# A change to a kernel

A Trainium2 kernel in raw Bass. Each change is traced through the code before it is run; then its result is given, and at the end why.

## The inputs

From the reference program:

~~~python
kernel_name = 'mk_adaln_ffn_d1_seqx_r4_f74301'
_drawn_inputs = setup_inputs
def setup_inputs(seed: int=0):
    np.random.seed(seed)
    _w = jnp.asarray
    def _rec_inputs():
        import jax
        import jax.numpy as jnp
        _rk = jax.random.key(seed)
        x = -1.394e-06 + 0.9999 * jax.random.normal(jax.random.fold_in(_rk, 1), (16, 256, 512), jnp.float32)
        _lenS = 256 - jax.random.randint(jax.random.fold_in(_rk, 7), (16,), 0, max(1, 256 // 4) + 1, jnp.int32)
        _lenS2 = 256 - jax.random.randint(jax.random.fold_in(_rk, 8), (16,), 0, max(1, 256 // 4) + 1, jnp.int32)
        cond_2048 = -0.00499425 + 1.0058 * jax.random.normal(jax.random.fold_in(_rk, 11), (16, 512), jnp.float32)
        return (x, cond_2048)
    x, cond_2048 = _rec_inputs()
    def _L0_cond_setup():
        import jax, jax.numpy as jnp
        import numpy as np
        B, T, D = (16, 128, 512)
        key = jax.random.key(seed)
        k0, k1, k2, k3 = jax.random.split(key, 4)
        scale = 1.0 / np.sqrt(D)
        return {'initial_state': jax.random.normal(k0, (B, D), jnp.float32), 'inputs': jax.random.normal(k1, (B, T, D), jnp.float32), 'W_ih': jax.random.normal(k2, (D, 3 * D), jnp.float32) * scale, 'W_hh': jax.random.normal(k3, (D, 3 * D), jnp.float32) * scale, 'b_ih': jnp.zeros((3 * D,), jnp.float32), 'b_hh': jnp.zeros((3 * D,), jnp.float32)}
    _L0_cond_all = _L0_cond_setup()
    _L0_cond_in = {k: v for k, v in _L0_cond_all.items() if k in ('W_ih', 'W_hh', 'b_ih', 'b_hh')}
    del _L0_cond_all
    def _L0_ffn_setup():
        import jax, jax.numpy as jnp
        import numpy as np
        IN_F, OUT_F = (512, 512)
        N_EXPERTS, RANK, TOP_K = (8, 128, 2)
        key = jax.random.key(seed)
        k_x, k_r, k_a, k_b = jax.random.split(key, 4)
        hidden_states = jax.random.normal(k_x, (4, 1024, IN_F), dtype=jnp.float32)
        router_w = jax.random.normal(k_r, (IN_F, N_EXPERTS), dtype=jnp.float32) * IN_F ** (-0.5)
        Wa = jax.random.normal(k_a, (N_EXPERTS, IN_F, RANK), dtype=jnp.float32) * IN_F ** (-0.5)
        Wb = jax.random.normal(k_b, (N_EXPERTS, RANK, OUT_F), dtype=jnp.float32) * RANK ** (-0.5)
        return {'hidden_states': hidden_states, 'router_w': router_w, 'Wa': Wa, 'Wb': Wb}
    _L0_ffn_all = _L0_ffn_setup()
    _L0_ffn_in = {k: v for k, v in _L0_ffn_all.items() if k in ('router_w', 'Wa', 'Wb')}
    del _L0_ffn_all
    return {'x': x, 'cond_2048': cond_2048, 'L0_cond_W_ih': _L0_cond_in['W_ih'], 'L0_cond_W_hh': _L0_cond_in['W_hh'], 'L0_cond_b_ih': _L0_cond_in['b_ih'], 'L0_cond_b_hh': _L0_cond_in['b_hh'], 'L0_ffn_router_w': _L0_ffn_in['router_w'], 'L0_ffn_Wa': _L0_ffn_in['Wa'], 'L0_ffn_Wb': _L0_ffn_in['Wb']}
def setup_inputs(seed=0):
    import zlib
    import numpy as np
    out = dict(_drawn_inputs(seed))
    spreads = {'L0_cond_b_ih': (0.0, 0.1), 'L0_cond_b_hh': (0.0, 0.1)}
    factors = {}
    for name, (base, spread) in spreads.items():
        noise = np.random.default_rng([zlib.crc32(name.encode()), seed]).standard_normal(out[name].shape)
        drawn = base * np.exp(spread * noise) if base else spread * noise
        out[name] = jnp.asarray(drawn.astype(out[name].dtype))
    for name, factor in factors.items():
        out[name] = (out[name] * factor).astype(out[name].dtype)
    return out
~~~

## The kernel

This version passes the check below. Lines that stand in the diff are not repeated here, as marked.

~~~python
from contextlib import ExitStack
import concourse.bass as bass
from concourse import mybir
F32 = mybir.dt.float32
F16 = mybir.dt.float16
BF16 = mybir.dt.bfloat16
U32 = mybir.dt.uint32
ALU = mybir.AluOpType
ACT = mybir.ActivationFunctionType
P = 128
PART_SCALE = 128.0
PROD_SCALE = PART_SCALE * PART_SCALE
TERMS = ((0, 0), (0, 1), (1, 0))
NORM_FLOOR = 1e-12
def wait(eng, sem, value):
    if isinstance(value, int) and value <= 0:
        return
    eng.wait_ge(sem, value)
def gru_moe_kernel(nc, x, cond, W_ih, W_hh, b_ih, b_hh, router_w, Wa, Wb, out):
    B, T, D = x.shape
    NE, _, R = Wa.shape
    K = D // P
    S = P // B
    NB = T // S
# ... lines 25 to 30 stand in the diff
            return ctx.enter_context(nc.sbuf_tensor(name, shape, dt))
        def ps(name, shape):
            return ctx.enter_context(nc.psum_tensor(name, shape, F32))
        def sem(name):
            return ctx.enter_context(nc.semaphore(name))
        whh32 = sb("whh32", [P, K, 3, K, P])
        wih32 = sb("wih32", [P, K, 3, K, P])
        wa32 = wih32[:, :, :, :, :].rearrange("p k g j c -> p (k g j c)")[:, 0:K * NE * R].rearrange(
            "p (k e r) -> p k e r", k=K, e=NE)
        wb32 = whh32[:, :, :, :, :].rearrange("p k g j c -> p (k g j c)")[:, 0:NE * D].rearrange(
            "p (e n) -> p e n", e=NE)
        rw32 = sb("rw32", [P, K, NE])
        whh = sb("whh", [P, 2, K, K, G], F16)
        wih = sb("wih", [P, 2, K, K, G], F16)
# ... lines 45 to 62 stand in the diff
        omz = sb("omz", [P, P])
        rhn = sb("rhn", [P, P])
# ... lines 65 to 70 stand in the diff
        sq2 = sb("sq2", [P, 2 * P])
        sqs = sb("sqs", [P, P])
        logit = sb("logit", [P, NE])
        ssum = sb("ssum", [P, 1])
        norm = sb("norm", [P, 1])
        normf = sb("normf", [P, 1])
        rnorm = sb("rnorm", [P, 1])
        top = sb("top", [P, 8])
        top_at = sb("top_at", [P, 8], U32)
        top_no = sb("top_no", [P, 8])
        gap = sb("gap", [P, 2])
        wt = sb("wt", [P, 2])
        wts = sb("wts", [P, 2])
        pick = sb("pick", [P, 2, NE])
        comb = sb("comb", [P, NE])
        y = sb("y", [P, 2, 2, P], F16)
        xres = sb("xres", [P, D])
# ... lines 88 to 109 stand in the diff
        xpart_done = sem("xpart_done")
        gates_done = sem("gates_done")
        rz_ready = sem("rz_ready")
        omz_ready = sem("omz_ready")
        rhn_ready = sem("rhn_ready")
        npre_ready = sem("npre_ready")
        n_ready = sem("n_ready")
        z_turned = sem("z_turned")
        v_ready = sem("v_ready")
        u_ready = sem("u_ready")
        u_turned = sem("u_turned")
        hhi_ready = sem("hhi_ready")
        h_ready = sem("h_ready")
        hlo_ready = sem("hlo_ready")
        hfhi_ready = sem("hfhi_ready")
        hflo_ready = sem("hflo_ready")
        sq_step = sem("sq_step")
        logits_done = sem("logits_done")
        ssum_done = sem("ssum_done")
        router_read = sem("router_read")
        top_step = sem("top_step")
        norm_ready = sem("norm_ready")
        rnorm_step = sem("rnorm_step")
        wt_ready = sem("wt_ready")
        comb_step = sem("comb_step")
        y_done = sem("y_done")
        yhi_ready = sem("yhi_ready")
        ylo_ready = sem("ylo_ready")
        o_done = sem("o_done")
# ... lines 139 to 171 stand in the diff
            def store(f):
# ... lines 173 to 195 stand in the diff
                store(i - 1)
            load_x(0, NB)
            load_residual(NB - 2)
            store(NB - 2)
            load_residual(NB - 1)
            store(NB - 1)
# ... lines 202 to 217 stand in the diff
                wait(pool, h_ready, (f + 1) * S + 1)
                h = hist[:, :, :, :].rearrange("p k s b -> p (k s b)")
                nc.gpsimd.tensor_tensor(sq[:, :], h, h, ALU.mult).then_inc(sq_step, 1)
                wait(pool, sq_step, f * SQ_STEPS + 1)
                nc.gpsimd.tensor_tensor(sq2[:, :], sq[:, 0:2 * P], sq[:, 2 * P:4 * P], ALU.add).then_inc(sq_step, 1)
                wait(pool, sq_step, f * SQ_STEPS + 2)
                wait(pool, ssum_done, f)
                nc.gpsimd.tensor_tensor(sqs[:, :], sq2[:, 0:P], sq2[:, P:2 * P], ALU.add).then_inc(sq_step, 1)
            def root(f):
                wait(pool, router_read, 2 * (f + 1))
                nc.gpsimd.tensor_tensor(norm[:, :], ssum[:, :], half_pow[:, :], ALU.pow).then_inc(norm_ready, 1)
            with pool.Fori(1, NB + 1) as i:
                square(i - 1)
# ... lines 231 to 242 stand in the diff
                wait(act, gates_done, n + 1)
                nc.scalar.activation(rz[:, :], g[:, P:3 * P], ACT.Sigmoid, scale=1 / PROD_SCALE).then_inc(rz_ready, 1)
                wait(act, rz_ready, n + 1)
                nc.scalar.activation(omz[:, :], rz[:, P:2 * P], ACT.Copy, scale=-PART_SCALE,
                                     bias=PART_SCALE).then_inc(omz_ready, 1)
                wait(act, npre_ready, n + 1)
                nc.scalar.activation(nn[:, :], npre[:, :], ACT.Tanh, scale=1 / PROD_SCALE).then_inc(n_ready, 1)
            def split_states(f):
                wait(act, h_ready, (f + 1) * S + 1)
                wait(act, y_done, f * NE)
                nc.scalar.activation(hf[:, 0, :, :], hist[:, :, :, :].rearrange("p k s b -> p k (s b)"),
                                     ACT.Copy).then_inc(hfhi_ready, 1)
            def split_y(m, e):
                wait(act, y_done, m + 1)
                wait(act, o_done, m - 1 if e else m)
                nc.scalar.activation(y[:, e % 2, 0, :], ybank[e % 2][:, 0:P], ACT.Copy,
                                     scale=1 / PART_SCALE).then_inc(yhi_ready, 1)
            def weigh(f):
                wait(act, rnorm_step, (f + 1) * RN_STEPS)
                wait(act, top_step, (f + 1) * TOP_STEPS)
                nc.scalar.activation(wt[:, :], gap[:, :], ACT.Sigmoid, scale=rnorm[:, :]).then_inc(wt_ready, 1)
            def block_of(i, gru=True, ffn=True):
                for s in range(S):
                    if s == 0 and ffn:
                        split_states(i - 1)
                    if gru:
                        gru_step(i * S + s, s)
                        if s == 5:
                            split_x(i + 1)
                    if not ffn:
                        split_weights(N_GRU_SPLITS + s)
                        if s == 7:
                            split_weights(N_GRU_SPLITS + 8)
                    if ffn:
                        if s <= 6:
                            split_y((i - 1) * NE + s, s)
                        if s == 1:
                            weigh(i - 1)
# ... lines 281 to 288 stand in the diff
                split_weights(n)
            block_of(0, ffn=False)
            with act.Fori(1, NB) as i:
                block_of(i)
# ... lines 293 to 302 stand in the diff
                q, q1 = s % 2, (s + 1) % 2
                wait(dve, rz_ready, n + 1)
# ... lines 305 to 319 stand in the diff
                    wait(dve, hfhi_ready, i)
                    wait(dve, hflo_ready, i)
                    wait(dve, sq_step, (i - 1) * SQ_STEPS + 1)
                nc.vector.tensor_tensor(hist[:, :, s, :], uTq, v[:, :, :], ALU.add).then_inc(h_ready, 1)
                wait(dve, h_ready, n + 2)
                wait(dve, hhi_ready, n + 2)
                nc.vector.tensor_tensor(st[:, q1, 1, :, B * q1:B * q1 + B], hist[:, :, s, :],
                                        st[:, q1, 0, :, B * q1:B * q1 + B], ALU.subtract).then_inc(hlo_ready, 1)
            def split_states(f):
                wait(dve, hfhi_ready, f + 1)
                nc.vector.tensor_tensor(hf[:, 1, :, :], hist[:, :, :, :].rearrange("p k s b -> p k (s b)"),
                                        hf[:, 0, :, :], ALU.subtract).then_inc(hflo_ready, 1)
            def split_y(m, e):
                wait(dve, yhi_ready, m + 1)
                nc.vector.scalar_tensor_tensor(out=y[:, e % 2, 1, :], in0=ybank[e % 2][:, 0:P],
                                               scalar=1 / PART_SCALE, in1=y[:, e % 2, 0, :],
                                               op0=ALU.mult, op1=ALU.subtract).then_inc(ylo_ready, 1)
            def rank_experts(f):
                wait(dve, logits_done, f + 1)
                wait(dve, ssum_done, f + 1)
                nc.vector.tensor_copy(logit[:, :], rbank[:, 0:NE]).then_inc(router_read, 1)
                wait(dve, router_read, 2 * f + 1)
                nc.vector.tensor_copy(ssum[:, :], rbank[:, NE:NE + 1]).then_inc(router_read, 1)
                nc.vector.max(top[:, :], logit[:, :]).then_inc(top_step, 1)
                t0 = f * TOP_STEPS
                wait(dve, top_step, t0 + 1)
                nc.vector.tensor_tensor(gap[:, 0:1], top[:, 0:1], top[:, 1:2], ALU.subtract).then_inc(top_step, 1)
                nc.vector.tensor_tensor(gap[:, 1:2], top[:, 1:2], top[:, 0:1], ALU.subtract).then_inc(top_step, 1)
                nc.vector.max_index(top_at[:, :], top[:, :], logit[:, :]).then_inc(top_step, 1)
                wait(dve, top_step, t0 + 4)
                nc.vector.tensor_copy(top_no[:, :], top_at[:, :]).then_inc(top_step, 1)
            def invert_norm(f):
                r0 = f * RN_STEPS
                wait(dve, norm_ready, f + 1)
                nc.vector.tensor_scalar(normf[:, :], norm[:, :], NORM_FLOOR * PART_SCALE, PART_SCALE,
                                        ALU.max, ALU.mult).then_inc(rnorm_step, 1)
                wait(dve, rnorm_step, r0 + 1)
                nc.vector.reciprocal(rnorm[:, :], normf[:, :]).then_inc(rnorm_step, 1)
            def combine(f):
                c0 = f * COMB_STEPS
                wait(dve, wt_ready, f + 1)
                nc.vector.tensor_scalar(wts[:, :], wt[:, :], 1 / PROD_SCALE, None, ALU.mult).then_inc(comb_step, 1)
                wait(dve, top_step, (f + 1) * TOP_STEPS)
                wait(dve, comb_step, c0 + 1)
                for t in range(2):
                    nc.vector.tensor_scalar(pick[:, t, :], expert_no[:, :], top_no[:, t:t + 1], wts[:, t:t + 1],
                                            ALU.is_equal, ALU.mult).then_inc(comb_step, 1)
                wait(dve, comb_step, c0 + 3)
# ... lines 368 to 374 stand in the diff
                    wait(dve, xres_loaded, 16 * (f + 1))
                if e == NE - 1:
                    wait(dve, out_sent, 16 * f)
                wait(dve, acc_done, m)
                nc.vector.scalar_tensor_tensor(out=(outb if e == NE - 1 else acc)[:, :], in0=bank[:, :],
                                               scalar=comb[:, e:e + 1], in1=(xres if e == 0 else acc)[:, :],
                                               op0=ALU.mult, op1=ALU.add).then_inc(acc_done, 1)
            def block_of(i, gru=True, ffn=True):
                f = i - 1
                for s in range(S):
                    if s == 0 and ffn:
# ... lines 386 to 391 stand in the diff
                        split_weights(N_GRU_SPLITS + s)
                        if s == 7:
                            split_weights(N_GRU_SPLITS + 8)
                    if ffn:
                        if s <= 6:
                            split_y(f * NE + s, s)
                        if s == 6:
                            split_y(f * NE + 7, 7)
                        if s == 0:
                            rank_experts(f)
                        if s == 1:
                            invert_norm(f)
                            combine(f)
                        if s >= 1:
# ... lines 406 to 431 stand in the diff
            split_x(0)
            for n in range(N_GRU_SPLITS):
                split_weights(n)
            block_of(0, ffn=False)
            with dve.Fori(1, NB) as i:
                block_of(i)
# ... lines 438 to 463 stand in the diff
                    mm.then_inc(xpart_done, 1)
            def state_part(n, s):
                g = gates[s // 2 % 2]
                for ph, pw in TERMS:
                    if pw == 0:
                        wait(pe, (hhi_ready, hlo_ready)[ph], n + 1)
                    for k in range(K):
                        for j in range(K):
                            mm = nc.tensor.matmul(g[32 * j:32 * j + 32, P:4 * P], st[:, s % 2, ph, k, :],
                                                  whh[:, pw, k, j, :], start=False, stop=True,
                                                  skip_group_check=True)
                mm.then_inc(gates_done, 1)
# ... lines 476 to 482 stand in the diff
                        mm = nc.tensor.matmul(rbank[:, 0:NE], hf[:, ph, k, :], rw[:, pw, k, :], start=(n == 0),
                                              stop=(n == 3 * K - 1), skip_group_check=True)
                        n += 1
                mm.then_inc(logits_done, 1)
            def sum_squares(f):
                wait(pe, sq_step, (f + 1) * SQ_STEPS)
                nc.tensor.matmul(rbank[:, NE:NE + 1], sqs[:, :], ones[:, :], start=False, stop=True,
                                 skip_group_check=True).then_inc(ssum_done, 1)
            def expert_down(f, e):
                m = f * NE + e
                wait(pe, ylo_ready, m - 1 if e else m)
                n = 0
                for k in range(K):
                    for ph, pw in TERMS:
                        mm = nc.tensor.matmul(ybank[e % 2][:, 0:P], wa[:, pw, k, e, :], hf[:, ph, k, :],
                                              start=(n == 0), stop=(n == 3 * K - 1))
                        n += 1
# ... lines 500 to 508 stand in the diff
                mm.then_inc(o_done, 1)
            def block_of(i, gru=True, ffn=True):
                f = i - 1
                for s in range(S):
                    n = i * S + s
                    if gru:
                        state_part(n, s)
                    if ffn:
                        if s == 0:
                            logits(f)
                        if s <= 6:
                            expert_down(f, s)
                        if s == 6:
                            expert_down(f, 7)
# ... lines 523 to 536 stand in the diff
                        if 1 <= s <= 6:
                            expert_up(f, s - 1)
# ... lines 539 to 554 stand in the diff
                block_of(i)
            block_of(NB, gru=False)
_INS = ['x', 'cond_2048', 'L0_cond_W_ih', 'L0_cond_W_hh', 'L0_cond_b_ih', 'L0_cond_b_hh', 'L0_ffn_router_w',
        'L0_ffn_Wa', 'L0_ffn_Wb']
def kernel(**inputs):
    import numpy as np
    import concourse.bacc as bacc
    from concourse.bass_utils import run_bass_kernel_spmd
    nc = bacc.Bacc("TRN2", target_bir_lowering=False, num_devices=1)
    arrays, args = {}, []
    for name in _INS:
        a = np.ascontiguousarray(inputs[name])
        arrays[f"in_{name}"] = a
        args.append(nc.dram_tensor(f"in_{name}", a.shape, mybir.dt.from_np(a.dtype), kind="ExternalInput").ap())
    shape = inputs['x'].shape
    args.append(nc.dram_tensor("out_0", shape, F32, kind="ExternalOutput").ap())
    gru_moe_kernel(nc, *args)
    return run_bass_kernel_spmd(nc, [arrays], core_ids=[0]).results[0]["out_0"]
~~~

## The check

Each version is built for the chip and then run in the instruction-level simulator with its race detector on. The run must end, and the outputs must be finite and agree with the reference within bounds. A version can fail by a data race, a semaphore race, a deadlock, NaN or inf, wrong values, a read of memory that it has not written, or a refusal by the build. The simulator fills memory that was never written with NaN and refuses most reads of bytes that still belong to an earlier tile.

## Change 1, to the kernel above

~~~diff
--- before.py
+++ after.py
@@ -25,6 +25,7 @@
     G = 3 * P
     assert B * 2 == 32 and R == P and D == K * P and K == 4 and NE == S == 8
     x_blocks = x.rearrange("b (n t) d -> n t b d", t=S)
+    x_parts = x.rearrange("b (n r q) (j c) -> n j q b r c", q=2, r=S // 2, j=K)
     out_blocks = out.rearrange("b (n t) d -> n t b d", t=S)
     with ExitStack() as ctx:
         def sb(name, shape, dt=F32):
@@ -45,18 +46,19 @@
         wa = sb("wa", [P, 2, K, NE, R], F16)
         wb = sb("wb", [P, 2, NE, D], F16)
         rw = sb("rw", [P, 2, K, NE], F16)
-        bias32 = sb("bias32", [2, K, 4, P])
-        bias_rest = sb("bias_rest", [2, K * 4 * P])
-        bias_part = sb("bias_part", [2, K * 4 * P], BF16)
-        bias_rows = sb("bias_rows", [P, K, 4 * P], BF16)
-        bias_ones = sb("bias_ones", [P, 32], BF16)
-        ident = sb("ident", [P, P])
+        bias32 = sb("bias32", [2 * K * 4, P])
+        bias_rest = sb("bias_rest", [2 * K * 4, 2, P])
+        bias_part = sb("bias_part", [2 * K * 4, 3, P], BF16)
+        bias_rows = sb("bias_rows", [P, 4 * P], BF16)
+        bias_sel = sb("bias_sel", [P, K, 32], BF16)
         ones = sb("ones", [P, 1])
         half_pow = sb("half_pow", [P, 1])
         expert_no = sb("expert_no", [P, NE])
-        cond_sb = sb("cond_sb", [B, D])
-        xin = sb("xin", [P, D])
-        xp = sb("xp", [P, 2, K, P], F16)
+        cond_sb = sb("cond_sb", [P, P])
+        cond_t = sb("cond_t", [P, K, 32])
+        xin = sb("xin", [P, S // 2, P])
+        xt = sb("xt", [P, S // 2, K, 32])
+        xp = sb("xp", [P, 2, S // 2, K, 32], F16)
         st = sb("st", [P, 2, 2, K, 32], F16)
         hist = sb("hist", [P, K, S, B])
         rz = sb("rz", [P, 2 * P])
@@ -65,6 +67,8 @@
         npre = sb("npre", [P, P])
         nn = sb("nn", [P, P])
         u = sb("u", [P, P])
+        zt = sb("zt", [P, K, 32])
+        ut = sb("ut", [P, K, 32])
         v = sb("v", [P, K, B])
         hf = sb("hf", [P, 2, K, P], F16)
         sq = sb("sq", [P, K * P])
@@ -88,22 +92,21 @@
         acc = sb("acc", [P, D])
         outb = sb("outb", [P, D])
         gates = [ps(f"gates{i}", [P, 4 * P]) for i in range(2)]
-        turned = ps("turned", [P, 4 * P])
-        xturn = ps("xturn", [P, 4 * P])
         ybank = [ps(f"ybank{i}", [P, 4 * P]) for i in range(2)]
-        obank = ps("obank", [P, 4 * P])
+        obank = [ps(f"obank{i}", [P, 4 * P]) for i in range(2)]
         rbank = ps("rbank", [P, 4 * P])
-        zT = turned[:, 0:P].rearrange("p (k c) -> p k c", c=32)
-        uT = turned[:, P:2 * P].rearrange("p (k c) -> p k c", c=32)
-        c0T = turned[:, 0:K * B].rearrange("p (k c) -> p k c", c=B)
         consts_ready = sem("consts_ready")
-        small_loaded = sem("small_loaded")
-        whh_loaded, wih_loaded, wa_loaded, wb_loaded = (sem(f"w{n}_loaded") for n in ("hh", "ih", "a", "b"))
+        cond_loaded = sem("cond_loaded")
+        bias_loaded = sem("bias_loaded")
+        bias_placed = sem("bias_placed")
+        whh_loaded = [sem(f"whh{k}_loaded") for k in range(K)]
+        wih_loaded = [sem(f"wih{k}_loaded") for k in range(K)]
+        wa_loaded, wb_loaded, rw_loaded = sem("wa_loaded"), sem("wb_loaded"), sem("rw_loaded")
         hi_split = sem("hi_split")
         weights_split = sem("weights_split")
         bias_step = sem("bias_step")
         xin_loaded = sem("xin_loaded")
-        c0_turned = sem("c0_turned")
+        cond_turned = sem("cond_turned")
         x_turned = sem("x_turned")
         xhi_ready = sem("xhi_ready")
         xlo_ready = sem("xlo_ready")
@@ -139,33 +142,35 @@
         acc_done = sem("acc_done")
         xres_loaded = sem("xres_loaded")
         out_sent = sem("out_sent")
-        N_CONST = 7
+        N_CONST = 8
         SQ_STEPS, TOP_STEPS, RN_STEPS, COMB_STEPS = 3, 5, 2, 4
+        N_XIN = 16 * 2 * K
         SPLITS = []
         for k in range(K):
             for g in range(3):
-                SPLITS.append((whh_loaded, whh32[:, k, g, :, :],
-                               [whh[:, p, k, :, g * P:(g + 1) * P] for p in range(2)]))
-        N_HH_SPLITS = len(SPLITS)
+                r0 = (g + 1) % 3 * P
+                SPLITS.append((wih_loaded[k], 16, wih32[:, k, g, :, :],
+                               [wih[:, p, k, :, r0:r0 + P] for p in range(2)]))
+        N_IH_SPLITS = len(SPLITS)
         for k in range(K):
             for g in range(3):
-                r0 = (g + 1) % 3 * P
-                SPLITS.append((wih_loaded, wih32[:, k, g, :, :],
-                               [wih[:, p, k, :, r0:r0 + P] for p in range(2)]))
+                SPLITS.append((whh_loaded[k], 16, whh32[:, k, g, :, :],
+                               [whh[:, p, k, :, g * P:(g + 1) * P] for p in range(2)]))
         N_GRU_SPLITS = len(SPLITS)
-        SPLITS.append((small_loaded, rw32[:, :, :], [rw[:, p, :, :] for p in range(2)]))
+        SPLITS.append((rw_loaded, 16 * K * K, rw32[:, :, :], [rw[:, p, :, :] for p in range(2)]))
+        for k in range(K):
+            SPLITS.append((wa_loaded, 16 * K * K, wa32[:, k, :, :], [wa[:, p, k, :, :] for p in range(2)]))
         for e in range(0, NE, 2):
-            SPLITS.append((wb_loaded, wb32[:, e:e + 2, :], [wb[:, p, e:e + 2, :] for p in range(2)]))
-        for k in range(K):
-            SPLITS.append((wa_loaded, wa32[:, k, :, :], [wa[:, p, k, :, :] for p in range(2)]))
-        LOADED = {whh_loaded: 16, wih_loaded: 16, small_loaded: 16 * 8, wb_loaded: 16, wa_loaded: 16 * K}
-        N_SMALL = 16 * 8
+            SPLITS.append((wb_loaded, 16, wb32[:, e:e + 2, :], [wb[:, p, e:e + 2, :] for p in range(2)]))
         block = ctx.enter_context(nc.Block())
         @block.sync
         def _(sp):
             def load_x(blk, n):
                 wait(sp, x_turned, n)
-                sp.dma_start(xin[:, :], x_blocks[blk]).then_inc(xin_loaded, 16)
+                for j in range(K):
+                    for q in range(2):
+                        p0 = 32 * j + B * q
+                        sp.dma_start(xin[p0:p0 + B, :, :], x_parts[blk, j, q]).then_inc(xin_loaded, 16)
             def load_residual(f):
                 wait(sp, acc_done, f * NE)
                 sp.dma_start(xres[:, :], x_blocks[f]).then_inc(xres_loaded, 16)
@@ -173,23 +178,35 @@
                 wait(sp, acc_done, (f + 1) * NE)
                 sp.dma_start(out_blocks[f], outb[:, :]).then_inc(out_sent, 16)
             load_x(0, 0)
-            sp.dma_start(cond_sb[:, :], cond).then_inc(small_loaded, 16)
-            sp.dma_start(whh32[:, :, :, :, :].rearrange("p k g j c -> p k (g j c)"),
-                         W_hh.rearrange("(k p) n -> p k n", p=P)).then_inc(whh_loaded, 16)
-            wait(sp, consts_ready, N_CONST)
             for row, b, gs in ((0, b_ih, ((0, 1), (1, 2), (2, 0))), (1, b_hh, ((0, 1), (1, 2), (2, 3)))):
                 for g, region in gs:
-                    sp.dma_start(bias32[row:row + 1, :, region, :],
-                                 b[g * D:(g + 1) * D].rearrange("(a j c) -> a j c", a=1, c=P)
-                                 ).then_inc(small_loaded, 16)
-            sp.dma_start(rw32[:, :, :], router_w.rearrange("(k p) e -> p k e", p=P)).then_inc(small_loaded, 16)
+                    wait(sp, consts_ready, 1)
+                    r0 = row * 4 * K + region
+                    sp.dma_start(bias32[r0:r0 + 4 * (K - 1) + 1:4, :],
+                                 b[g * D:(g + 1) * D].rearrange("(j c) -> j c", c=P)).then_inc(bias_loaded, 16)
+            wait(sp, consts_ready, 2)
+            for j in range(K):
+                sp.dma_start(cond_sb[32 * j:32 * j + B, :], cond[:, j * P:(j + 1) * P]).then_inc(cond_loaded, 16)
+            wait(sp, bias_step, 5)
+            wait(sp, consts_ready, 3)
+            for n in range(3):
+                for row in range(2):
+                    r0, s0 = 2 * n + row, row * 4 * K
+                    for j in range(K):
+                        sp.dma_start(bias_rows[6 * j + r0:6 * j + r0 + 1, :], bias_part[s0 + 4 * j:s0 + 4 * j + 4, n, :]).then_inc(bias_placed, 16)
+            for k in range(K):
+                for j in range(K):
+                    d0 = j * P + k * 32
+                    sp.dma_start(rw32[32 * j:32 * j + 32, k, :], router_w[d0:d0 + 32, :]).then_inc(rw_loaded, 16)
             load_x(1, 1)
-            wait(sp, weights_split, N_HH_SPLITS)
+            wait(sp, weights_split, N_IH_SPLITS)
+            for k in range(K):
+                for j in range(K):
+                    d0 = j * P + k * 32
+                    sp.dma_start(wa32[32 * j:32 * j + 32, k, :, :],
+                                 Wa[:, d0:d0 + 32, :].rearrange("e p r -> p e r")).then_inc(wa_loaded, 16)
+            wait(sp, weights_split, N_GRU_SPLITS)
             sp.dma_start(wb32, Wb.rearrange("e r n -> r e n")).then_inc(wb_loaded, 16)
-            wait(sp, weights_split, N_GRU_SPLITS)
-            for k in range(K):
-                sp.dma_start(wa32[:, k, :, :], Wa[:, k * P:(k + 1) * P, :].rearrange("e p r -> p e r")
-                             ).then_inc(wa_loaded, 16)
             with sp.Fori(1, NB - 1) as i:
                 load_x(i + 1, i + 1)
                 load_residual(i - 1)
@@ -202,16 +219,21 @@
             wait(sp, out_sent, 16 * NB)
         @block.gpsimd
         def _(pool):
-            nc.gpsimd.memset(bias32[:, :, :, :], 0.0).then_inc(consts_ready, 1)
-            nc.gpsimd.memset(bias_rows[:, :, :], 0.0).then_inc(consts_ready, 1)
-            nc.gpsimd.memset(bias_ones[:, :], PROD_SCALE).then_inc(consts_ready, 1)
+            nc.gpsimd.memset(bias32[:, :], 0.0).then_inc(consts_ready, 1)
+            nc.gpsimd.memset(cond_sb[:, :], 0.0).then_inc(consts_ready, 1)
+            nc.gpsimd.memset(bias_rows[:, :], 0.0).then_inc(consts_ready, 1)
+            nc.gpsimd.memset(bias_sel[:, :, :], PROD_SCALE).then_inc(consts_ready, 1)
             nc.gpsimd.memset(st[:, :, :, :, :], 0.0).then_inc(consts_ready, 1)
             nc.gpsimd.memset(ones[:, :], 1.0).then_inc(consts_ready, 1)
             nc.gpsimd.memset(half_pow[:, :], 0.5).then_inc(consts_ready, 1)
-            nc.gpsimd.memset(ident[:, :], 0.0).then_inc(consts_ready, 1)
-            pool.wait_ge(consts_ready, N_CONST)
-            nc.gpsimd.affine_select(out=ident[:, :], in_=ident[:, :], compare_op=ALU.not_equal, fill=1.0,
-                                    base=0, pattern=[[-1, P]], channel_multiplier=1).then_inc(consts_ready, 1)
+            pool.wait_ge(consts_ready, 7)
+            nc.gpsimd.affine_select(out=bias_sel[:, :, :], in_=bias_sel[:, :, :], compare_op=ALU.is_ge, fill=0.0,
+                                    base=0, pattern=[[-6, K], [0, 32]], channel_multiplier=1
+                                    ).then_inc(consts_ready, 1)
+            pool.wait_ge(consts_ready, 8)
+            nc.gpsimd.affine_select(out=bias_sel[:, :, :], in_=bias_sel[:, :, :], compare_op=ALU.is_ge, fill=0.0,
+                                    base=5, pattern=[[6, K], [0, 32]], channel_multiplier=-1
+                                    ).then_inc(consts_ready, 1)
             nc.gpsimd.iota(expert_no[:, :], pattern=[[1, NE]], base=0, channel_multiplier=0,
                            allow_small_or_imprecise_dtypes=True).then_inc(consts_ready, 1)
             def square(f):
@@ -231,12 +253,16 @@
                 root(i - 1)
         @block.scalar
         def _(act):
-            act.dma_start(wih32[:, :, :, :, :].rearrange("p k g j c -> p k (g j c)"),
-                          W_ih.rearrange("(k p) n -> p k n", p=P)).then_inc(wih_loaded, 16)
+            for w32, w, loaded in ((wih32, W_ih, wih_loaded), (whh32, W_hh, whh_loaded)):
+                rows = w.rearrange("(j k c) n -> k j c n", j=K, k=K)
+                for k in range(K):
+                    act.dma_start(w32[:, k, :, :, :].rearrange("p g j c -> p (g j c)"), rows[k]
+                                  ).then_inc(loaded[k], 16)
             def split_x(n):
                 wait(act, x_turned, n + 1)
                 wait(act, xpart_done, n * S // 2)
-                nc.scalar.activation(xp[:, 0, :, :].rearrange("p k c -> p (k c)"), xturn[:, :], ACT.Copy,
+                nc.scalar.activation(xp[:, 0].rearrange("p r k c -> p (r k c)"),
+                                     xt[:, :, :, :].rearrange("p r k c -> p (r k c)"), ACT.Copy,
                                      scale=PART_SCALE).then_inc(xhi_ready, 1)
             def gru_step(n, s):
                 g = gates[s // 2 % 2]
@@ -281,8 +307,8 @@
                         if s == 6:
                             split_y((i - 1) * NE + 7, 7)
             def split_weights(n):
-                loaded, src, (hi, _) = SPLITS[n]
-                wait(act, loaded, LOADED[loaded])
+                loaded, count, src, (hi, _) = SPLITS[n]
+                wait(act, loaded, count)
                 nc.scalar.activation(hi, src, ACT.Copy, scale=PART_SCALE).then_inc(hi_split, 1)
             split_x(0)
             for n in range(N_GRU_SPLITS):
@@ -293,10 +319,17 @@
             block_of(NB, gru=False)
         @block.vector
         def _(dve):
+            def turn_x(n):
+                wait(dve, xin_loaded, N_XIN * (n + 1))
+                wait(dve, xhi_ready, n)
+                wait(dve, xlo_ready, n)
+                nc.vector.transpose(xt[:, :, :, :].rearrange("p r k c -> p (r k c)"),
+                                    xin[:, :, :].rearrange("p r c -> p (r c)")).then_inc(x_turned, 1)
             def split_x(n):
                 wait(dve, xhi_ready, n + 1)
-                nc.vector.scalar_tensor_tensor(out=xp[:, 1, :, :].rearrange("p k c -> p (k c)"), in0=xturn[:, :],
-                                               scalar=PART_SCALE, in1=xp[:, 0, :, :].rearrange("p k c -> p (k c)"),
+                nc.vector.scalar_tensor_tensor(out=xp[:, 1].rearrange("p r k c -> p (r k c)"),
+                                               in0=xt[:, :, :, :].rearrange("p r k c -> p (r k c)"),
+                                               scalar=PART_SCALE, in1=xp[:, 0].rearrange("p r k c -> p (r k c)"),
                                                op0=ALU.mult, op1=ALU.subtract).then_inc(xlo_ready, 1)
             def gru_step(n, s, i, ffn):
                 g = gates[s // 2 % 2]
@@ -305,15 +338,18 @@
                 nc.vector.tensor_tensor(rhn[:, :], rz[:, 0:P], g[:, 3 * P:4 * P], ALU.mult).then_inc(rhn_ready, 1)
                 wait(dve, rhn_ready, n + 1)
                 nc.vector.tensor_tensor(npre[:, :], rhn[:, :], g[:, 0:P], ALU.add).then_inc(npre_ready, 1)
+                nc.vector.transpose(zt[:, :, :].rearrange("p k c -> p (k c)"), rz[:, P:2 * P]).then_inc(z_turned, 1)
                 wait(dve, z_turned, n + 1)
-                nc.vector.tensor_tensor(v[:, :, :], zT[:, :, B * q:B * q + B], hist[:, :, (s - 1) % S, :],
+                nc.vector.tensor_tensor(v[:, :, :], zt[:, :, B * q:B * q + B], hist[:, :, (s - 1) % S, :],
                                         ALU.mult).then_inc(v_ready, 1)
                 wait(dve, omz_ready, n + 1)
                 wait(dve, n_ready, n + 1)
                 nc.vector.tensor_tensor(u[:, :], omz[:, :], nn[:, :], ALU.mult).then_inc(u_ready, 1)
+                wait(dve, u_ready, n + 1)
+                nc.vector.transpose(ut[:, :, :].rearrange("p k c -> p (k c)"), u[:, :]).then_inc(u_turned, 1)
                 wait(dve, v_ready, n + 1)
                 wait(dve, u_turned, n + 1)
-                uTq = uT[:, :, B * q:B * q + B]
+                uTq = ut[:, :, B * q:B * q + B]
                 nc.vector.tensor_tensor(st[:, q1, 0, :, B * q1:B * q1 + B], uTq, v[:, :, :],
                                         ALU.add).then_inc(hhi_ready, 1)
                 if s == 0 and ffn:
@@ -368,7 +404,7 @@
                 nc.vector.tensor_tensor(comb[:, :], pick[:, 0, :], pick[:, 1, :], ALU.add).then_inc(comb_step, 1)
             def add_expert(f, e):
                 m = f * NE + e
-                bank = rbank if e == NE - 1 else obank
+                bank = obank[e % 2]
                 wait(dve, o_done, m + 1)
                 if e == 0:
                     wait(dve, comb_step, (f + 1) * COMB_STEPS)
@@ -386,6 +422,8 @@
                         split_states(f)
                     if gru:
                         gru_step(i * S + s, s, i, ffn)
+                        if s == 4:
+                            turn_x(i + 1)
                         if s == 5:
                             split_x(i + 1)
                     if not ffn:
@@ -406,26 +444,32 @@
                             add_expert(f, s - 1)
                         if s == 7:
                             add_expert(f, 7)
-            dve.wait_ge(small_loaded, N_SMALL)
-            dve.wait_ge(consts_ready, N_CONST + 2)
-            rows = bias_rows[:, :, :].rearrange("p k c -> p (k c)")
-            src = bias32[:, :, :, :].rearrange("p j g c -> p (j g c)")
-            for n in range(3):
-                nc.vector.tensor_copy(bias_part[:, :], src).then_inc(bias_step, 1)
-                dve.wait_ge(bias_step, 3 * n + 1)
-                nc.vector.tensor_copy(rows[32 * n:32 * n + 2, :], bias_part[:, :]).then_inc(bias_step, 1)
-                nc.vector.tensor_tensor(bias_rest[:, :], src, bias_part[:, :], ALU.subtract).then_inc(bias_step, 1)
-                dve.wait_ge(bias_step, 3 * n + 3)
-                src = bias_rest[:, :]
-            dve.wait_ge(c0_turned, 1)
-            nc.vector.tensor_scalar(hist[:, :, S - 1, :], c0T, PART_SCALE, None, ALU.mult).then_inc(h_ready, 1)
+            dve.wait_ge(bias_loaded, 16 * 6)
+            nc.vector.tensor_copy(bias_part[:, 0, :], bias32[:, :]).then_inc(bias_step, 1)
+            dve.wait_ge(bias_step, 1)
+            nc.vector.tensor_tensor(bias_rest[:, 0, :], bias32[:, :], bias_part[:, 0, :], ALU.subtract
+                                    ).then_inc(bias_step, 1)
+            dve.wait_ge(bias_step, 2)
+            nc.vector.tensor_copy(bias_part[:, 1, :], bias_rest[:, 0, :]).then_inc(bias_step, 1)
+            dve.wait_ge(bias_step, 3)
+            nc.vector.tensor_tensor(bias_rest[:, 1, :], bias_rest[:, 0, :], bias_part[:, 1, :], ALU.subtract
+                                    ).then_inc(bias_step, 1)
+            dve.wait_ge(bias_step, 4)
+            nc.vector.tensor_copy(bias_part[:, 2, :], bias_rest[:, 1, :]).then_inc(bias_step, 1)
+            dve.wait_ge(cond_loaded, 16 * K)
+            nc.vector.transpose(cond_t[:, :, :].rearrange("p k c -> p (k c)"), cond_sb[:, :]).then_inc(cond_turned, 1)
+            dve.wait_ge(cond_turned, 1)
+            nc.vector.tensor_scalar(hist[:, :, S - 1, :], cond_t[:, :, 0:B], PART_SCALE, None, ALU.mult
+                                    ).then_inc(h_ready, 1)
             dve.wait_ge(h_ready, 1)
+            dve.wait_ge(consts_ready, 5)
             nc.vector.tensor_copy(st[:, 0, 0, :, 0:B], hist[:, :, S - 1, :]).then_inc(hhi_ready, 1)
             dve.wait_ge(hhi_ready, 1)
             nc.vector.tensor_tensor(st[:, 0, 1, :, 0:B], hist[:, :, S - 1, :], st[:, 0, 0, :, 0:B],
                                     ALU.subtract).then_inc(hlo_ready, 1)
+            turn_x(0)
             def split_weights(n):
-                _, src, (hi, lo) = SPLITS[n]
+                _, _, src, (hi, lo) = SPLITS[n]
                 wait(dve, hi_split, n + 1)
                 nc.vector.scalar_tensor_tensor(out=lo, in0=src, scalar=PART_SCALE, in1=hi, op0=ALU.mult,
                                                op1=ALU.subtract).then_inc(weights_split, 1)
@@ -438,26 +482,19 @@
             block_of(NB, gru=False)
         @block.tensor
         def _(pe):
-            def turn_x(n):
-                wait(pe, xin_loaded, 16 * (n + 1))
-                wait(pe, xlo_ready, n)
-                for k in range(K):
-                    mm = nc.tensor.transpose(xturn[:, k * P:(k + 1) * P], xin[:, k * P:(k + 1) * P], ident[:, :])
-                mm.then_inc(x_turned, 1)
             def x_half(pair, half, blk):
                 g = gates[pair % 2]
                 if half == 0:
                     if pair % (S // 2) == 0:
                         wait(pe, xhi_ready, blk + 1)
                         wait(pe, xlo_ready, blk + 1)
-                    for j in range(K):
-                        nc.tensor.matmul(g[32 * j:32 * j + 32, :], bias_ones[:, :], bias_rows[:, j, :],
-                                         start=True, stop=False, skip_group_check=True)
-                c = 32 * (pair % (S // 2))
+                    nc.tensor.matmul(g[:, :], bias_sel[:, :, :].rearrange("p j c -> p (j c)"), bias_rows[:, :],
+                                     start=True, stop=False, skip_group_check=True)
+                r = pair % (S // 2)
                 for k in range(2 * half, 2 * half + 2):
                     for ph, pw in TERMS:
                         for j in range(K):
-                            mm = nc.tensor.matmul(g[32 * j:32 * j + 32, 0:G], xp[:, ph, k, c:c + 32],
+                            mm = nc.tensor.matmul(g[32 * j:32 * j + 32, 0:G], xp[:, ph, r, k, :],
                                                   wih[:, pw, k, j, :], start=False, stop=False,
                                                   skip_group_check=True)
                 if half == 1:
@@ -476,7 +513,7 @@
             def logits(f):
                 wait(pe, hfhi_ready, f + 1)
                 wait(pe, hflo_ready, f + 1)
-                wait(pe, acc_done, f * NE)
+                wait(pe, router_read, 2 * f)
                 n = 0
                 for k in range(K):
                     for ph, pw in TERMS:
@@ -500,9 +537,9 @@
                 mm.then_inc(y_done, 1)
             def expert_up(f, e):
                 m = f * NE + e
-                bank = rbank if e == NE - 1 else obank
+                bank = obank[e % 2]
                 wait(pe, ylo_ready, m + 1)
-                wait(pe, acc_done, m - 1 if e == NE - 1 else m)
+                wait(pe, acc_done, m - 1 if e else m)
                 for n, (ph, pw) in enumerate(TERMS):
                     mm = nc.tensor.matmul(bank[:, :], y[:, e % 2, ph, :], wb[:, pw, e, :], start=(n == 0),
                                           stop=(n == 2))
@@ -523,14 +560,7 @@
                         if s == 7:
                             expert_up(f, 6)
                     if gru:
-                        wait(pe, rz_ready, n + 1)
-                        nc.tensor.transpose(turned[:, 0:P], rz[:, P:2 * P], ident[:, :]).then_inc(z_turned, 1)
-                        if s == 4:
-                            turn_x(i + 1)
                         x_half(s // 2 + 1, s % 2, i + 1)
-                        wait(pe, v_ready, n + 1)
-                        wait(pe, u_ready, n + 1)
-                        nc.tensor.transpose(turned[:, P:2 * P], u[:, :], ident[:, :]).then_inc(u_turned, 1)
                     if ffn:
                         if s == 0:
                             sum_squares(f)
@@ -539,16 +569,11 @@
                         if s == 7:
                             expert_up(f, 7)
             pe.wait_ge(consts_ready, N_CONST + 2)
-            pe.wait_ge(xin_loaded, 16)
-            pe.wait_ge(small_loaded, N_SMALL)
-            for k in range(K):
-                mm = nc.tensor.transpose(turned[:, k * B:(k + 1) * B], cond_sb[:, k * P:(k + 1) * P], ident[0:B, 0:B])
-            mm.then_inc(c0_turned, 1)
-            turn_x(0)
-            pe.wait_ge(bias_step, 9)
-            pe.wait_ge(weights_split, N_GRU_SPLITS)
+            pe.wait_ge(bias_placed, 16 * 6 * K)
+            pe.wait_ge(weights_split, N_IH_SPLITS)
             x_half(0, 0, 0)
             x_half(0, 1, 0)
+            pe.wait_ge(weights_split, N_GRU_SPLITS)
             block_of(0, ffn=False)
             pe.wait_ge(weights_split, len(SPLITS))
             with pe.Fori(1, NB) as i:
~~~

### Trace

1. Diff, in order.
   - `x_parts` is a new DRAM view with indices n j q b r c.
   - `bias32`/`bias_rest`/`bias_part` move to 32 partitions. `bias_rows` becomes [128, 512], and `bias_sel` replaces `bias_ones`.
   - `ident`, `turned` and `xturn` go. `cond_sb`, `xin` and `xp` are reshaped. `cond_t`, `xt`, `zt`, `ut` are new.
   - `obank` becomes two banks.
   - Load semaphores are split per k or per tensor. SPLITS is reordered. `N_CONST` = 8, `N_XIN` = 128.
   - SP: eight DMAs per x block, blocked bias/cond/rw/Wa loads, `bias_placed`.
   - Pool: seven memsets, two selects, one iota.
   - ACT: weight rows per k; `split_x` reads `xt`.
   - DVE: `turn_x`, z and u transposes, new prelude, `obank[e % 2]`.
   - PE: one bias matmul, no transposes, new waits in `logits` and `expert_up`.

2. Transpose layout. The Trainium skill's VectorE page says a DVE transpose gives independently transposed 32×32 blocks, SBUF to SBUF. Gates row 32j+b, column 32k+c is feature 128j+32k+c. So `zt[32j+c, k, b]` and `ut` hold that feature at partition 32j+c, slot k. Does every contraction operand use this numbering?
   - W: `"(j k c) n -> k j c n"` puts row 128j+32k+c at partition 32j+c. Yes.
   - `router_w` and `Wa`: `d0 = j * P + k * 32` into partitions 32j..32j+31. Yes.
   - cond: `cond_sb[32 * j:32 * j + B, :]` gets columns 128j.., and its transpose gives `cond_t[32j+c, k, b]`. Yes.
   - `Wb` contracts over r, so it is unaffected.

3. x. `xin[32j+16q+b, r, c]` = x[b, 8n+2r+q, 128j+c]. The 512 columns are 16 blocks, so `xt[32j+c, r, k, 16q+b]` is step 2r+q. `xp[:, ph, r, k, :]` is [128, 32] and writes gates rows 32j+16q+b. That matches `B * q:B * q + B` in `v`. All 128 partitions of `xin` are written by the eight DMAs.

4. Bias. The DMA destination rows row·16+region+4j are a leading-dim step, with last stop 19+13 = 32, in bounds. The absent regions (row 0 region 3, row 1 region 0) stay zero from the memset, ordered by `wait(sp, consts_ready, 1)`. Each row 6j+2n+row of `bias_rows` takes four source partitions of 128, regions 0..3, giving 512 columns. The [1,512] against [4,128] shapes have equal counts; the passing x load already pairs [128,512] with [8,16,512]. The selects keep p−6j ≥ 0 and 5+6j−p ≥ 0, six rows per j; rows 24 up are zero. The matmul to `g[:, :]` is exactly one 2 KiB bank, and its start clears all four quadrants before accumulation. Values are right.

5. Constants count. Memsets in order: bias32 1, cond_sb 2, bias_rows 3, bias_sel 4, st 5, ones 6, half_pow 7; selects 8, 9; iota 10. PE waits `N_CONST + 2` = 10. The selects wait 7 and then 8, so the second in-place select sees the first. DVE now waits only 5 before touching `st`, and no longer for iota. Is `expert_no` then unordered in `combine`? `rank_experts` on DVE waits `logits_done`, which PE sends after its wait for 10, so iota is ordered through PE. `bias_part` is complete at `bias_step` 5, which SP awaits. `cond_sb` loads follow consts 2.

6. x pipeline counts, NB = 32. Turn 0 waits 128 and load 1 waits `x_turned` 1, so no two blocks are in flight on `xin_loaded`. Middle trip i = 15: `turn_x(16)` waits 2176; SP trip 15 loads it after `store(13)`, which needs acc_done 112, reached at the end of DVE block 14. Last: `turn_x(32)` uses `load_x(0, NB)`, issued after `store(29)`, which needs 240, complete at DVE block 30. WAR on `xt`: `turn_x(n)` waits `xhi_ready` n and `xlo_ready` n, both readers of block n−1.

7. Could the cycle DVE–ACT–PE hang at s = 5? ACT waits `x_turned` i+2, given at DVE s = 4, and `xpart_done` 4(i+1). For i = 0, pairs 0..3 finish at PE s = 5, whose printed predecessors need only earlier state work. PE s = 6 then waits for the splits. No cycle. In the prelude, SP needs `bias_step` 5, which DVE reaches on loads already issued; `load_x(1, 1)` precedes the weight waits.

8. Removed PE waits: `rz_ready`, `v_ready`, `u_ready`. Did they protect a gates bank? At s = 2, `x_half(2, 0)` clears bank 0, last read in step 1. PE has already passed `hhi_ready` 3 in `state_part`; that increment follows step 1's `npre` read through `n_ready`. At s = 0 of a later block the same wait covers step 7. `rz` is rewritten only after `gates_done` n+2, which follows `hhi_ready` and therefore the z transpose and `v`.

9. DVE neighbours. The z transpose follows the `rz_ready` wait, and `v` waits `z_turned`. The u transpose waits `u_ready`, and the `st` write waits `u_turned`. Re-use of `zt` follows the prior `v_ready` wait; `ut` follows the prior `h_ready` and `hhi_ready` waits. These explicit waits matter because the pipeline drain does not make a same-engine read safe, as the VectorE page warns.

10. Banks. `expert_up` waits acc_done m−1 for e ≥ 1, so the reader of m−2 in the same `obank` is finished; e = 0 waits m, which is stricter. `logits(f)` waits `router_read` 2f, both copies of f−1, and `rbank` has no expert use now. `sum_squares` with start=False lands on a bit cleared by `logits`. Total is 2+2+2+1 = 7 banks of 8.

11. Weights. IH splits are 0..11, HH 12..23, rw 24, wa 25..28, wb 29..32: nine late splits, matching s = 0..7 plus one. `wa32` aliases `wih32` and loads after 12; `wb32` aliases `whh32` and loads after 24. DVE's count follows ACT's hi half each time. Multi-DMA semaphores (rw 256, wa 256, cond 64, bias 96, placed 384) are awaited at their full totals. SBUF shrinks in bias rows and grows by only a few KiB elsewhere.

12. Legality left over: fp32 operands of the DVE transpose. The Trainium skill gives 32-multiples and no dtype limit for it; 128 and 512 columns comply. Partial indexing such as `xp[:, 0]` fits NumPy-like slicing.

13. Weighing: no fault followed to a failure. The riskiest new access is the one-partition `bias_rows` DMA from four partitions, closed by equal element order and `pe.wait_ge(bias_placed, 16 * 6 * K)`. The riskiest ordering is the bank clear in `x_half`, closed by `wait(pe, (hhi_ready, hlo_ready)[ph], n + 1)`. The forecast is that the version passes, with residual risk of a builder refusal.

Verdict before the run: it passes the check (chance of passing: 86 in 100).

### Result

The version passed the check.

## Why change 1 passed

A near version failed with a semaphore race:

~~~text
SemaphoreRace: Activation (I-340) waits for semaphore $114 rw_loaded >= 64, which can be met by SP (I-103) (incremented it to 16), SP (I-104) (incremented it to 32), SP (I-105) (incremented it to 48), SP (I-106) (incremented it to 64) and also by SP (I-115) (incremented it to 208), SP (I-116) (incremented it to 224), SP (I-117) (incremented it to 240), SP (I-118) (incremented it to 256): on hardware the wait may pass after either.
~~~

From that version to this one:

~~~diff
--- before.py
+++ after.py
@@ -158,5 +158,5 @@
                                [whh[:, p, k, :, g * P:(g + 1) * P] for p in range(2)]))
         N_GRU_SPLITS = len(SPLITS)
-        SPLITS.append((rw_loaded, 16 * K, rw32[:, :, :], [rw[:, p, :, :] for p in range(2)]))
+        SPLITS.append((rw_loaded, 16 * K * K, rw32[:, :, :], [rw[:, p, :, :] for p in range(2)]))
         for k in range(K):
             SPLITS.append((wa_loaded, 16 * K * K, wa32[:, k, :, :], [wa[:, p, k, :, :] for p in range(2)]))
~~~

The fragile place is the router weight load. Change 1 replaces one DMA with a `for k` / `for j` nest of 4 × 4 = 16 DMAs, each filling 32 partitions of one `rw32` slot and each adding 16 to `rw_loaded`, for a total of 256. ACT reads all of `rw32` after `wait(act, loaded, count)`, so only 256 proves that every piece has landed.

The line that keeps it right is `SPLITS.append((rw_loaded, 16 * K * K, rw32[:, :, :], ...))`. The near version had `16 * K`, which is 64. Its message names SP I-103 to I-106 reaching 64, and also I-115 to I-118 reaching 208 to 256. I-103 to I-118 are sixteen instructions, matching the loop. Four completions out of sixteen could meet the wait, with the other pieces of `rw32` possibly not loaded.

The deciding rule is behind the message: an increment that a wait did not count must be ordered after the wait or after the increments that the wait counted. The Trainium skill's DMA page gives the chip side: nothing orders DMAs across the 16 engines, and two DMAs in flight on one semaphore can fill each other's count. At the full total no substitution is left. The effect of the short count on a chip is not run.

The trace in hindsight. The forecast was right. Step 11 decided the near version's point: it lists `rw 256` among semaphores "awaited at their full totals". The other totals recount as stated: wa 256, cond 64, bias 96, placed 384, and 128 per x block.

Step 12 rested on a guess for the fp32 DVE transpose. Step 4 likewise assumed that a one-partition destination accepts a four-partition source. The pass settles both for the build and simulator only.

To carry over. When one load is split into a nest of DMAs on a shared semaphore, multiply out every loop level and check that the consumer waits for the full total, because a smaller count can be met by some of the DMAs while others have not landed.
